# A change to a kernel

A Trainium2 kernel in raw Bass. Each change is traced through the code before it is run; then its result is given, and at the end why.

## The inputs

The reference program's inputs, by name, type and shape:

~~~text
x: float32 [1, 256, 512]
ctx_2048: float32 [1, 4096, 512]
L0_xattn_wq: float32 [512, 2048]
L0_xattn_wk: float32 [512, 512]
L0_xattn_wv: float32 [512, 512]
L0_xattn_wo: float32 [2048, 512]
L0_xattn_wk_ctx: float32 [512, 512]
L0_xattn_wv_ctx: float32 [512, 512]
L0_xattn_q_norm_w: float32 [128]
L0_xattn_k_norm_w: float32 [128]
L0_attn_W_in: float32 [2320, 512]
L0_attn_conv_w: float32 [1280, 4]
L0_attn_conv_b: float32 [1280]
L0_attn_dt_bias: float32 [16]
L0_attn_A_log: float32 [16]
L0_attn_D: float32 [16]
L0_attn_norm_weight: float32 [1024]
L0_attn_W_out: float32 [512, 1024]
L0_ffn_gate_w: float32 [512, 32]
L0_ffn_wg: float32 [32, 512, 192]
L0_ffn_wu: float32 [32, 512, 192]
L0_ffn_wd: float32 [32, 192, 512]
L0_ffn_sg: float32 [512, 384]
L0_ffn_su: float32 [512, 384]
L0_ffn_sd: float32 [384, 512]
~~~

## The kernel

This version passes the check below. Parts that the changes do not touch are left out, as marked.

~~~python
import numpy as np
import concourse.bass as bass
from concourse import mybir
F32 = mybir.dt.float32
F32R = mybir.dt.float32r
ALU = mybir.AluOpType
ACT = mybir.ActivationFunctionType
AX = mybir.AxisListType.X
P = 128
L, DM = 256, 512
TT = L // P
KD = DM // P
TC = 4096
NT = TC // P
NH, NKV, HD = 16, 4, 128
H2 = HD // 2
REP = NH // NKV
TK = TC + L
# ... lines 19 to 46 left out
NE, FE, TOPK, FS = 32, 192, 6, 384
NFS = FS // P
NFT = NFS + NE * FE // P
NRAW, NHL = 5, 5
# ... lines 51 to 56 left out
class Region:
    def __init__(self, nc, base, size):
        self.nc, self.base, self.size, self.used = nc, base, size, 0
    def take(self, name, shape, dtype=F32, parts=P):
        n = 4 * int(np.prod(shape))
        n = (n + 31) // 32 * 32
        assert self.used + n <= self.size, (name, self.used, n, self.size)
        t = self.nc.alloc_sbuf_tensor_at(name, [parts, *shape], dtype, offset=self.base + self.used)
        self.used += n
        return t
# ... lines 67 to 72 left out
    def wait_ge(self, sem, value):
        if self.seen.get(sem.name, 0) < value:
            self.seen[sem.name] = value
            self.e.wait_ge(sem, value)
class Plan:
    def __init__(self):
# ... lines 79 to 87 left out
        for i, c in enumerate(EARLY_CHUNKS):
# ... lines 89 to 122 left out
    def add(self, h, qt, c, bank=None):
        bank = self.next_bank() if bank is None else bank
# ... lines 125 to 145 left out
def build_program(nc, t):
    from contextlib import ExitStack
    ctx = ExitStack()
    with ctx:
# ... lines 150 to 159 left out
        bank = [ctx.enter_context(nc.psum_tensor(f"bank{i}", [P, 512], F32)) for i in range(8)]
# ... lines 161 to 164 left out
        ident = keep.take("ident", [P])
# ... lines 166 to 180 left out
        gate_w = keep.take("gate_w", [KD, NE])
# ... lines 182 to 188 left out
        xnT = front.take("xnT", [2, KD, L], F32R)
# ... lines 190 to 207 left out
        qT = [qreg.take("qT_hi", [NH, L], F32R), qreg.take("qT_lo", [NH, L], F32R)]
        late = [Region(nc, qreg.base + j * 4 * NH * L + 4 * (NH // 2) * L, 4 * (NH // 2) * L) for j in range(2)]
        k_self = [late[0].take(f"k_self{j}", [NKV, L], F32R) for j in range(2)]
# ... lines 211 to 215 left out
        pT = [[reg.take(f"pT_hi{i}", [512], F32R), reg.take(f"pT_lo{i}", [512], F32R)] for i, reg in enumerate([region["pt"]] * 3 + [sp_])]
# ... lines 217 to 224 left out
        outT = [Region(nc, region["q"].base + 16384 * j, 16384).take(f"outT{j}", [NH, L], F32R) for j in range(2)]
        head_out = [sp_.take(f"head_out{i}", [L]) for i in range(2)]
# ... lines 227 to 231 left out
        uT = m23.take("uT", [KD, L])
# ... lines 233 to 236 left out
        x_pad = m23.take("x_pad", [NCT, PAD + L])
        xc = m23.take("xc", [NCT, L])
# ... lines 239 to 249 left out
        conv_acc = [(ms if i < 2 else mv).take(f"conv_acc{i}", [L]) for i in range(4)]
# ... lines 251 to 254 left out
        g_m = [keep.take(f"g_m{i}", [P]) for i in range(2)]
        b_nat = keep.take("b_nat", [NS])
        junk = Region(nc, m23.base, 4096).take("junk", [DI])
        yT = Region(nc, m23.base + 4096, 8192).take("yT", [DI // P, L])
        ysum = keep.take("ysum", [TT, 1])
        yrs = keep.take("yrs", [TT, 1])
        rr = region["k"].again()
        e_raw = [rr.take(f"e_raw{i}", [3, 512]) for i in range(NRAW)]
        hq, hs = region["q"].again(), Region(nc, region["v"].base, 24576)
        fs = Region(nc, region["spare"].base, region["spare"].size)
        e_hl = [reg.take(f"e_hl{i}", [2, 3, 512], F32R) for i, reg in enumerate([hq, hq, hs, hs, fs])]
        over_xc = Region(nc, m23.base + 14464, 10240)
        fn = over_xc.take("fn", [TT, DM])
        fT = over_xc.take("fT", [KD, L])
        over_gate = Region(nc, m23.base + 24704, 8192)
        fT_hl = [over_gate.take("fT_hi", [KD, L], F32R), over_gate.take("fT_lo", [KD, L], F32R)]
        over_yT = Region(nc, m23.base, 8192)
        flat_c = [over_yT.take(f"flat_c{i}", [4 * L], parts=1) for i in range(2)]
        comb = region["s01"].again().take("comb", [NE, L])
# ... lines 274 to 279 stand in the diff
        cw = fs.take("cw", [TT, NE])
        csum = fs.take("csum", [TT, 1])
        crec = fs.take("crec", [TT, 1])
        cT = fs.take("cT", [L], parts=NE)
        consts = sem("consts")
        ln_stat, ln_rstd, ln_out, ln_turned = sem("ln_stat"), sem("ln_rstd"), sem("ln_out"), sem("ln_turned")
        w_ctx_in = wo_in = [sem(f"in_w_ctx_then_wo{k}") for k in range(KD)]
        first_in = [sem(f"in_first_then_e{s}") for s in range(BT)]
        ctx_in = [sem(f"in_ctx_then_e{i}") for i in range(NCR)]
        x_in, sides_in, w_raw_in = sem("in_x"), sem("in_sides"), sem("in_w_raw")
        k_out, v_out = [sem(f"out_k{i}") for i in range(2)], [sem(f"out_v{i}") for i in range(2)]
        self_out = sem("out_self")
        k_in, v_in = [sem(f"in_k{i}") for i in range(NPIECE)], [sem(f"in_v{i}") for i in range(NPIECE)]
        small_in, w_xb_in = sem("in_small"), sem("in_w_xb")
        w_xa_in, w_z_in, w_out_in = sem("in_w_xa"), sem("in_w_z"), sem("in_w_out")
        e_in, flat_in = ctx_in + first_in, [sem(f"in_flat{i}") for i in range(2)]
        ctx_total = [16 * (NBATCH // NCR)] * NCR + [16] * BT
        out_sent = sem("out_x")
        wc_hi, wc_lo, ctx_hi, ctx_lo, ctx_proj = sem("wc_hi"), sem("wc_lo"), sem("ctx_hi"), sem("ctx_lo"), sem("ctx_proj")
        ksq_done, kssq_done, krs_done, kn_done = sem("ksq"), sem("kssq"), sem("krs"), sem("kn")
        v_hi, v_lo, k_turned, ks_hi, ks_lo, k_tail = sem("v_hi"), sem("v_lo"), sem("k_turned"), sem("ks_hi"), sem("ks_lo"), sem("k_tail")
        w_hi, w_lo, xnT_hi, xnT_lo, rope_done = sem("w_hi"), sem("w_lo"), sem("xnT_hi"), sem("xnT_lo"), sem("rope_done")
        own_proj, own_sq, own_ssq, own_rs, own_nm, own_rot = (sem("own_" + n) for n in ("proj", "sq", "ssq", "rs", "nm", "rot"))
        own_turned, own_hi, own_lo, vself_hi, vself_lo = (sem("own_" + n) for n in ("turned", "hi", "lo", "vhi", "vlo"))
        scored, maxed, nmax, expd, pturned = sem("scored"), sem("maxed"), sem("nmax"), sem("expd"), sem("pturned")
        p_hi, p_lo, pv, inv, spread, rden_done = sem("p_hi"), sem("p_lo"), sem("pv"), sem("inv"), sem("spread"), sem("rden_done")
        ho, oT_hi, oT_lo = sem("ho"), sem("oT_hi"), sem("oT_lo")
        wo_hi_done, wo_lo_d, wo_lo_p, wo_done, x1 = sem("wo_hi_done"), sem("wo_lo_dve"), sem("wo_lo_pool"), sem("wo_done"), sem("x1")
        uT_done, ea_done, pads_w_out, zp, gated_z = (sem(n) for n in ("uT_done", "ea_done", "pads_w_out", "zp", "gated_z"))
        dt_mm, dtc, dt_exp, xp, xpad_done, conv, xc_done = (sem(n) for n in ("dt_mm", "dtc", "dt_exp", "xp", "xpad_done", "conv", "xc_done"))
        cs_done, gm_bt, gq, bnat_st, xt, xr = (sem(n) for n in ("cs_done", "gm_bt", "gq", "bnat_st", "xt", "xr"))
        dec_exp, drow, dsub_d, dsub_a, dec_e, dmask = (sem(n) for n in ("dec_exp", "drow", "dsub_dve", "dsub_act", "dec_e", "dmask"))
# ... lines 312 to 318 stand in the diff
        def step_of(i):
            return divmod(i - FIRST_OWN, 2)
        def ctx_arrived(b):
            return ctx_in[b % NCR], 16 * (b // NCR + (1 if b % NCR else 0))
# ... lines 323 to 330 stand in the diff
                port.wait_ge(*{0: (kn_done, NT - 1), 1: (kn_done, NT), 2: (v_lo, NT - 1), 6: (own_nm, NSTEP - TT), 7: (own_lo, NSTEP - TT)}[b])
            elif prev[0] == "chunk":
                port.wait_ge(maxed, prev[1] + 1)
            else:
                port.wait_ge(rden_done, prev[1] + 1)
        H15 = NH - 1
# ... lines 337 to 342 stand in the diff
            pe = Port(e)
            def three(dst, lhs, rhs, first=True, last=True):
                for m, (a, w) in enumerate(PRODUCTS):
                    done = e.matmul(dst, lhs(a), rhs(w), start=first and m == 0, stop=last and m == 2)
                return done
            def turn_rows(n, tt, src):
                b = 6 + tt
                for k in range(KD):
                    done = e.transpose(bank[b][:, k * P:(k + 1) * P], src[:, tt, k * P:(k + 1) * P], ident[:, :])
                done.then_inc(ln_turned, 1)
            def project(i):
                z = i % 2
                if i >= 2:
                    pe.wait_ge(kn_done, i - 1)
                    pe.wait_ge(v_lo, i - 1)
                for k in range(KD):
                    for n, (a, w) in enumerate(PRODUCTS):
                        pe.wait_ge((wc_hi, wc_lo)[w], k + 1)
                        pe.wait_ge((ctx_hi, ctx_lo)[a], i + 1)
# ... lines 362 to 365 left out
            def turn(i):
# ... lines 367 to 370 left out
                for g in range(NKV):
                    done = e.transpose(bank[tb][:, g * P:(g + 1) * P], k_normed[z][:, g * HD:(g + 1) * HD], ident[:, :])
                done.then_inc(k_turned, 1)
            def own_project(n):
# ... lines 375 to 382 left out
                for k in range(KD):
                    done = three(bank[6][:, :], lambda a: xnT[:, a, k, tt * P:(tt + 1) * P], lambda w: w_hl[c % 2][:, w, k, :],
                                 k == 0, k == KD - 1)
                done.then_inc(own_proj, 1)
            def own_turn(n):
# ... lines 388 to 393 left out
                for h in range(4):
                    done = e.transpose(bank[7][:, h * P:(h + 1) * P], normed[z][:, h * HD:(h + 1) * HD], ident[:, :])
# ... lines 396 to 410 left out
            def score(s):
                h, qt, c, b = plan.chunks[s]
                g, lo = h // REP, c * CH
                n = CH if c < NCHK - 1 else L
# ... lines 415 to 419 left out
                three(bank[b][:, 0:n], lambda a: qT[a][:, h, qt * P:(qt + 1) * P], lambda w: kT[:, w, lo:lo + n]).then_inc(scored, 1)
            def turn_weights(h, kk):
# ... lines 422 to 431 left out
                for i, (kt, qt) in enumerate([(kt, qt) for kt in (2 * kk, 2 * kk + 1) for qt in range(2)]):
                    pe.wait_ge(expd, plan.part_number[h, qt, plan.part_of(kt)] + 1)
                    done = e.transpose(bank[tb][:, i * P:(i + 1) * P], s_buf[2 * z + qt][:, kt * P:(kt + 1) * P], ident[:, :])
                done.then_inc(pturned, 1)
            def weigh(n):
# ... lines 437 to 448 left out
                for i, kt in enumerate((2 * kk, 2 * kk + 1)):
                    done = three(bank[5 + z][:, 0:L], lambda v: vN[:, v, kt, :], lambda p: ring[p][:, i * L:(i + 1) * L],
                                 kt == 0, kt == KTILES - 1)
                done.then_inc(pv, 1)
            def spread_sums(h):
# ... lines 454 to 456 left out
                e.matmul(bank[b][:, 0:L], ones[:, :], diag[h % 2][:, :, :].rearrange("p a b -> p (a b)"), start=True, stop=True).then_inc(spread, 1)
# ... lines 458 to 474 left out
            for tt in range(TT):
                wait_bank_after(pe, tt, None)
                for h in range(NH):
# ... lines 478 to 483 left out
                    for m, (a, w) in enumerate([(0, wo_hi), (0, wo_lo), (1, wo_hi)]):
# ... lines 485 to 509 left out
            for n, lo in enumerate(PAIRS):
# ... lines 511 to 521 left out
                for i in range(2):
                    ct = lo + i
                    for k in range(KD):
                        w = w_xb[:, k, (ct - 8) * P:(ct - 7) * P] if ct >= 8 else w_xa[:, k, ct * P:(ct + 1) * P]
                        done = e.matmul(bank[b][:, i * L:(i + 1) * L], w, uT[:, k, :], start=k == 0, stop=k == KD - 1)
# ... lines 527 to 537 left out
            e.transpose(bank[0][:, 0:P], xc[:, 8, 0:P], ident[:, :]).then_inc(gm_bt, 1)
            def x_rows(tt, c, bank_sem, bank_count):
# ... lines 540 to 542 left out
                for i in range(4):
                    done = e.transpose(bank[b][:, i * P:(i + 1) * P], xc[:, 4 * c + i, span], ident[:, :])
# ... lines 545 to 588 left out
            def turn_y(tt, c, bank_sem, bank_count):
# ... lines 590 to 592 left out
                for i in range(4):
                    done = e.transpose(bank[b][:, i * P:(i + 1) * P], y[:, tt, (4 * c + i) * P:(4 * c + i + 1) * P], ident[:, :])
# ... lines 595 to 602 left out
            def route_logits(tt):
                pe.wait_ge(fT_l, 2 * tt + 2)
                pe.wait_ge(small_in, 112)
                pe.wait_ge(yT_done, 2)
                for k in range(KD):
                    done = e.matmul(bank[3][:, tt * NE:(tt + 1) * NE], fT[:, k, tt * P:(tt + 1) * P], gate_w[:, k, :], start=k == 0, stop=k == KD - 1)
                done.then_inc(rl_ct, 1)
            turn_y(0, 0, dsub_a, 3)
            turn_y(0, 1, yrow, 1)
            pe.wait_ge(pads_w_out, 9)
            pe.wait_ge(xr, 8)
            project_y(0, 0)
            y_rows(1, 0, yrow, 4)
            y_rows(1, 1, dsub_d, 4)
            project_y(0, 1)
            turn_y(1, 0, dsub_a, 4)
            turn_y(1, 1, xds_off, 3)
            pe.wait_ge(xds_off, 4)
            project_y(1, 0)
            pe.wait_ge(ln_out, 5)
            pe.wait_ge(yrow, 6)
            turn_rows(4, 0, fn)
            project_y(1, 1)
            route_logits(0)
            pe.wait_ge(ln_out, 6)
            pe.wait_ge(yrow, 8)
# ... lines 629 to 650 stand in the diff
            for j in range(NFT):
# ... lines 652 to 660 stand in the diff
            for j in range(NFT - DOWN_LAG, NFT):
                down(j)
        def dve_program(e):
            dve = Port(e)
            def layernorm(n, tt, write_to):
                e.bn_stats(stats[:, tt, :], x_sb[:, tt, :]).then_inc(ln_stat, 1)
                dve.wait_ge(ln_stat, 3 * n + 1)
                e.bn_aggr(moments[:, tt, :], stats[:, tt, :]).then_inc(ln_stat, 1)
                dve.wait_ge(ln_stat, 3 * n + 2)
                e.tensor_scalar(shifted[:, tt, :], moments[:, tt, 1:2], 1e-5, None, ALU.add).then_inc(ln_stat, 1)
                dve.wait_ge(ln_rstd, n + 1)
                e.tensor_scalar(write_to[:, tt, :], x_sb[:, tt, :], moments[:, tt, 0:1], rstd[:, tt, :], ALU.subtract, ALU.mult).then_inc(ln_out, 1)
            def rest_of_k(i):
                slot, s, tb = (i // BT) % 2, i % BT, 4 + i % 2
                dve.wait_ge(ks_hi, i + 1)
                hi_at, lo_at = (k_stage[slot][:, :, j, s * P:(s + 1) * P] for j in range(2))
                e.scalar_tensor_tensor(out=lo_at, in0=bank[tb][:, :].rearrange("p (g t) -> p g t", g=NKV), scalar=k_w[:, 0:1], in1=hi_at,
                                       op0=ALU.mult, op1=ALU.subtract).then_inc(ks_lo, 1)
            def after(i):
# ... lines 680 to 683 left out
                e.tensor_scalar(k_ssq[z][:, :], k_ssq[z][:, :], 1.0 / HD, 1e-6, ALU.mult, ALU.add).then_inc(kssq_done, 1)
                dve.wait_ge(v_hi, i + 1)
                e.tensor_tensor(v_stage[slot][:, :, 1, s, :], bank[2 + z][:, :].rearrange("p (g d) -> p g d", g=NKV), v_stage[slot][:, :, 0, s, :],
                                ALU.subtract).then_inc(v_lo, 1)
                dve.wait_ge(krs_done, i + 1)
                e.tensor_tensor(heads(k_normed[z][:, :]), heads(bank[z][:, :]), per_head(k_rs[z][:, :]), ALU.mult).then_inc(kn_done, 1)
            def split_w(c):
                if c < NW:
                    z = c % 2
                    dve.wait_ge(w_hi, c + 1)
                    e.tensor_tensor(w_hl[z][:, 1], w_raw[:, :, :], w_hl[z][:, 0], ALU.subtract).then_inc(w_lo, 1)
            def own_split(n):
# ... lines 696 to 699 left out
                src = bank[7][:, :].rearrange("p (h t) -> p h t", h=4)
                hi, lo = (k_self[0][:, :, to], k_self[1][:, :, to]) if c == 0 else (qT[j][:, 4 * (c - 2):4 * (c - 1), to] for j in range(2))
                dve.wait_ge(own_hi, m + 1)
                e.tensor_tensor(lo, src, hi, ALU.subtract).then_inc(own_lo, 1)
            def own_rotate(n):
                c, tt, z = n // TT, n % TT, n % 2
                if c == 1:
                    dve.wait_ge(vself_hi, tt + 1)
                    e.tensor_tensor(v_self[1][:, tt, :], bank[6][:, :], v_self[0][:, tt, :], ALU.subtract).then_inc(vself_lo, 1)
# ... lines 709 to 714 left out
                e.tensor_scalar(ssq[z][:, :], ssq[z][:, :], 1.0 / HD, 1e-6, ALU.mult, ALU.add).then_inc(own_ssq, 1)
                dve.wait_ge(own_rs, m + 1)
                e.tensor_tensor(heads(normed[z][:, :]), heads(bank[6][:, :]), per_head(rs[z][:, :]), ALU.mult).then_inc(own_nm, 1)
                dve.wait_ge(own_nm, m + 1)
                dve.wait_ge(rope_done, 6 * (2 - j))
                for a, d in ((0, H2), (H2, 0)):
                    e.tensor_tensor(heads(turned[z][:, :])[:, :, a:a + H2], heads(normed[z][:, :])[:, :, d:d + H2],
                                    sin[:, a:a + H2].unsqueeze(1).to_broadcast([P, 4, H2]), ALU.mult).then_inc(own_rot, 1)
                e.tensor_tensor(heads(squares[z][:, :]), heads(normed[z][:, :]), cos.unsqueeze(1).to_broadcast([P, 4, HD]), ALU.mult).then_inc(own_rot, 1)
                dve.wait_ge(own_rot, 4 * m + 3)
                e.tensor_tensor(normed[z][:, :], turned[z][:, :], squares[z][:, :], ALU.add).then_inc(own_rot, 1)
            for k in range(KD):
                dve.wait_ge(wc_hi, k + 1)
                e.tensor_tensor(w_ctx[1][:, k], w_ctx_raw[:, k], w_ctx[0][:, k], ALU.subtract).then_inc(wc_lo, 1)
            for i in range(NT):
# ... lines 730 to 733 left out
                if i == 1:
                    for tt in range(TT):
                        dve.wait_ge(xnT_hi, tt + 1)
                        e.tensor_tensor(xnT[:, 1, :, tt * P:(tt + 1) * P], bank[6 + tt][:, :].rearrange("p (k t) -> p k t", k=KD),
                                        xnT[:, 0, :, tt * P:(tt + 1) * P], ALU.subtract).then_inc(xnT_lo, 1)
# ... lines 739 to 750 left out
            def evict(s):
# ... lines 752 to 762 left out
                if c < NCHK - 1:
                    e.tensor_scalar(s_buf[row][:, lo:lo + CH], bank[b][:, 0:CH], 1.0, None, ALU.mult, ALU.max,
                                    accum_out=chunk_max[row][:, c:c + 1]).then_inc(maxed, 1)
                else:
                    e.tensor_tensor_reduce(out=s_buf[row][:, lo:lo + L], in0=bank[b][:, 0:L], in1=causal[:, (1 - qt) * P:(3 - qt) * P], scale=1.0,
                                           scalar=MASKED, op0=ALU.add, op1=ALU.max, accum_out=chunk_max[row][:, c:c + 1]).then_inc(maxed, 1)
            def maximum(h, qt):
# ... lines 770 to 773 left out
                e.tensor_scalar(neg_max[row][:, :], row_max[row][:, :], -SCALE, None, ALU.mult).then_inc(nmax, 1)
            def invert_sums(h):
# ... lines 776 to 781 left out
                for qt in range(2):
                    e.tensor_scalar(diag[z][:, qt, :], ident[:, :], rden[z][:, qt, 0:1], None, ALU.mult).then_inc(inv, 1)
            def finish_head(h):
# ... lines 785 to 789 left out
                e.tensor_tensor(head_out[z][:, :], bank[5 + z][:, 0:L], rden_all[z][:, :], ALU.mult).then_inc(ho, 1)
            def rest_of_wo(i):
                if i % 2 == 0:
                    dve.wait_ge(wo_hi_done, i + 1)
                    e.tensor_tensor(wo_lo[:, i, :], wo_sb[:, i, :], wo_hi[:, i, :], ALU.subtract).then_inc(wo_lo_d, 1)
# ... lines 795 to 805 left out
            for h in range(NH):
                for kk in range(NPAIR):
# ... lines 808 to 812 left out
                    e.tensor_tensor(ring[1][:, :], bank[tb][:, :], ring[0][:, :], ALU.subtract).then_inc(p_lo, 1)
# ... lines 814 to 835 left out
            e.scalar_tensor_tensor(out=ac_, in0=v_, scalar=-1.0, in1=v_, op0=ALU.mult, op1=ALU.max).then_inc(dtc, 1)
            def softplus_steps():
# ... lines 838 to 842 left out
                yield e.tensor_tensor(s_, ex_, rl_, ALU.mult).then_inc(dtc, 1)
                dve.wait_ge(dtc, 5)
                yield e.tensor_tensor(s2_, s_, s_, ALU.mult).then_inc(dtc, 1)
                dve.wait_ge(dtc, 6)
                yield e.tensor_scalar(ac_, s2_, 1.0 / 17, None, ALU.mult).then_inc(dtc, 1)
                for n, q in enumerate(range(15, 2, -2)):
                    dve.wait_ge(dtc, 7 + n)
                    yield e.scalar_tensor_tensor(out=ac_, in0=ac_, scalar=1.0 / q, in1=s2_, op0=ALU.add, op1=ALU.mult).then_inc(dtc, 1)
                dve.wait_ge(dtc, 14)
                yield e.scalar_tensor_tensor(out=ac_, in0=ac_, scalar=1.0, in1=s_, op0=ALU.add, op1=ALU.mult).then_inc(dtc, 1)
                yield e.tensor_scalar(rl_, v_, 0.0, None, ALU.max).then_inc(dtc, 1)
                dve.wait_ge(dtc, 16)
                yield e.scalar_tensor_tensor(out=dt_, in0=ac_, scalar=2.0, in1=rl_, op0=ALU.mult, op1=ALU.add).then_inc(dtc, 1)
                dve.wait_ge(dtc, 17)
                dve.wait_ge(ea_done, 1)
                yield e.scalar_tensor_tensor(out=dA_, in0=dt_, scalar=-1.0, in1=ea2, op0=ALU.mult, op1=ALU.mult).then_inc(dtc, 1)
            softplus = softplus_steps()
            for n, lo in enumerate(PAIRS):
                dve.wait_ge(xpad_done, n + 1)
                dve.wait_ge(pads_w_out, 1)
                for j in range(DCONV):
                    for i in range(2):
                        ct, z = lo + i, 2 * (n % 2) + i
                        if j == 0:
                            if n >= 2:
                                dve.wait_ge(xc_done, 2 * (n - 2) + i + 1)
                            e.tensor_scalar(conv_acc[z][:, :], x_pad[:, ct, 0:L], conv_w[:, ct, 0:1], None, ALU.mult).then_inc(conv, 1)
                        else:
                            dve.wait_ge(conv, 8 * n + 2 * (j - 1) + i + 1)
                            e.scalar_tensor_tensor(out=conv_acc[z][:, :], in0=x_pad[:, ct, j:j + L], scalar=conv_w[:, ct, j:j + 1], in1=conv_acc[z][:, :],
                                                   op0=ALU.mult, op1=ALU.add).then_inc(conv, 1)
# ... lines 874 to 878 left out
            e.tensor_tensor(dec0[:, :], bank[5][:, 64:64 + MH], cs[:, 0, :], ALU.subtract).then_inc(cs_done, 1)
            for tt in range(TT):
                dve.wait_ge(gm_bt, tt + 1)
                e.tensor_tensor(g_m[tt][:, :], bank[6 + tt][:, 0:P], upto[:, :], ALU.mult).then_inc(gq, 1)
            def x_rows(tt, c):
                b, hh, cc = BANK_X[tt, c], slice(8 * c, 8 * c + 8), slice(c * 512, (c + 1) * 512)
                src = bank[b][:, :].rearrange("p (h d) -> p h d", h=8)
                dve.wait_ge(xt, NUM[tt, c] + 1)
                dve.wait_ge(dtc, 17)
                e.tensor_tensor(xdt[tt][:, hh, :], src, dtb[7][:, tt, hh].unsqueeze(2).to_broadcast([P, 8, MP]), ALU.mult).then_inc(xr, 1)
                dve.wait_ge(xp, 5)
                e.tensor_tensor(xD[:, tt, cc].rearrange("p (h d) -> p h d", h=8), src, d_all[:, hh].unsqueeze(2).to_broadcast([P, 8, MP]),
                                ALU.mult).then_inc(xr, 1)
            def decay_rows(tt, c):
# ... lines 893 to 895 left out
                for i in range(4):
                    done = e.tensor_scalar(decays[tt][:, h0 + i, :], bank[b][:, i * P:(i + 1) * P], cs[:, tt, h0 + i:h0 + i + 1], 0.0, ALU.subtract, ALU.min)
                done.then_inc(dsub_d, 1)
            def mask_rows(tt, c):
# ... lines 900 to 902 left out
                e.tensor_tensor(decays[tt][:, hh, :], decays[tt][:, hh, :], g_m[tt][:, :].unsqueeze(1).to_broadcast([P, 8, P]), ALU.mult).then_inc(dmask, 1)
            def y_rows(tt, c):
# ... lines 905 to 913 left out
                e.tensor_tensor(y[:, tt, cc], y[:, tt, cc], gate[:, tt, cc], ALU.mult).then_inc(yrow, 1)
# ... lines 915 to 920 left out
            def scale_of_y(tt):
                dve.wait_ge(ysq_done, tt + 1)
                e.tensor_scalar(ysum[:, tt, :], ysum[:, tt, :], 1.0 / DI, 1e-5, ALU.mult, ALU.add).then_inc(ys2, 1)
            def second_sum(tt):
                dve.wait_ge(yp, tt + 1)
                dve.wait_ge(yrs_done, tt + 1)
                e.scalar_tensor_tensor(out=x_sb[:, tt, :], in0=bank[4 + tt][:, :], scalar=yrs[:, tt, :], in1=x_sb[:, tt, :],
                                       op0=ALU.mult, op1=ALU.add).then_inc(x2, 1)
# ... lines 929 to 931 left out
            for c in range(2):
# ... lines 933 to 935 left out
                e.tensor_tensor(xds[:, c * 512:(c + 1) * 512].rearrange("p (h d) -> p h d", h=8), xdt[0][:, hh, :],
                                dec0[:, hh].unsqueeze(2).to_broadcast([P, 8, MP]), ALU.mult).then_inc(xds_off, 1)
# ... lines 938 to 946 left out
            for c in range(2):
# ... lines 948 to 950 left out
                e.tensor_tensor(xds[:, cc].rearrange("p (h d) -> p h d", h=8), bank[b][:, :].rearrange("p (h d) -> p h d", h=8),
                                ecs[:, hh].unsqueeze(2).to_broadcast([P, 8, MP]), ALU.mult).then_inc(xds_off, 1)
# ... lines 953 to 961 left out
            def rest_of_e(j):
                src, dst = e_raw[j % NRAW], e_hl[j % NHL]
                dve.wait_ge(e_hi, j + 1)
                e.tensor_tensor(dst[:, 1], src[:, :, :], dst[:, 0], ALU.subtract).then_inc(e_lo, 1)
            def tokens_turned(tt):
                src = bank[6 + tt][:, :].rearrange("p (k t) -> p k t", k=KD)
                sl = slice(tt * P, (tt + 1) * P)
                dve.wait_ge(fT_h, tt + 1)
                e.tensor_tensor(fT_hl[1][:, :, sl], src, fT_hl[0][:, :, sl], ALU.subtract).then_inc(fT_l, 1)
                e.tensor_copy(fT[:, :, sl], src).then_inc(fT_l, 1)
            dve.wait_ge(x2, 1)
            layernorm(4, 0, fn)
            rest_of_e(0)
            rest_of_e(1)
            tokens_turned(0)
            second_sum(1)
            dve.wait_ge(x2, 2)
            layernorm(5, 1, fn)
            tokens_turned(1)
            dve.wait_ge(sg_done, 1)
            dve.wait_ge(sent, 2)
            for tt in range(TT):
                e.max(top[:, tt, :], scores_x[:, tt, :]).then_inc(topk, 1)
            for tt in range(TT):
                dve.wait_ge(topk, 1 + tt)
                e.tensor_copy(top[:, tt, TOPK:8], scores_x[:, tt, NE:NE + 2]).then_inc(topk, 1)
            for tt in range(TT):
                dve.wait_ge(topk, 3 + tt)
                e.match_replace(replaced[:, tt, :], top[:, tt, :], scores_x[:, tt, :], -4.0).then_inc(topk, 1)
            for tt in range(TT):
                dve.wait_ge(topk, 5 + tt)
                e.tensor_scalar(replaced[:, tt, 0:NE], replaced[:, tt, 0:NE], -3.0, None, ALU.is_lt).then_inc(topk, 1)
            for tt in range(TT):
                dve.wait_ge(topk, 7 + tt)
                e.tensor_tensor(cw[:, tt, :], replaced[:, tt, 0:NE], scores_x[:, tt, 0:NE], ALU.mult).then_inc(topk, 1)
            for tt in range(TT):
                dve.wait_ge(topk, 9 + tt)
                e.reduce_sum(csum[:, tt, :], cw[:, tt, :], AX).then_inc(topk, 1)
            for tt in range(TT):
                dve.wait_ge(topk, 11 + tt)
                e.tensor_scalar(csum[:, tt, :], csum[:, tt, :], 1e-20, None, ALU.add).then_inc(topk, 1)
            for tt in range(TT):
                dve.wait_ge(topk, 13 + tt)
                e.reciprocal(crec[:, tt, :], csum[:, tt, :]).then_inc(topk, 1)
# ... lines 1006 to 1026 stand in the diff
        def act_program(e):
            act = Port(e)
            def split_ctx(i):
                b, s, z = i // BT, i % BT, i % 2
                if b == 0:
                    act.wait_ge(first_in[s], 16)
                else:
                    act.wait_ge(*ctx_arrived(b))
                if i >= 2:
                    act.wait_ge(ctx_proj, i - 1)
                e.copy(ctx_hl[z][:, 0], ctx_raw[b % NCR][:, s]).then_inc(ctx_hi, 1)
            def main_of_k(i):
                b, s, tb = i // BT, i % BT, 4 + i % 2
                slot = b % 2
                act.wait_ge(k_turned, i + 1)
                act.wait_ge(sides_in, 64)
                if b >= 2:
                    act.wait_ge(k_out[slot], 16 * (b // 2))
                e.activation(k_stage[slot][:, :, 0, s * P:(s + 1) * P], bank[tb][:, :].rearrange("p (g t) -> p g t", g=NKV), ACT.Copy,
# ... lines 1046 to 1132 left out
            for h in range(NH):
                z = h % 2
                for kk in range(NPAIR):
# ... lines 1136 to 1151 left out
                    if kk == SPREAD_AT:
                        act.wait_ge(spread, h + 1)
                        e.copy(rden_all[z][:, :], bank[plan.spread_bank[h]][:, 0:L]).then_inc(rden_done, 1)
# ... lines 1155 to 1166 left out
            def gate_z(tt, c):
                act.wait_ge(zp, 2 * tt + c + 1)
                e.activation(gate[:, tt, c * 512:(c + 1) * 512], bank[(3, 4)[c]][:, :], ACT.Silu).then_inc(gated_z, 1)
            gate_z(0, 0)
            gate_z(0, 1)
            for n, lo in enumerate(PAIRS):
                act.wait_ge(xp, n + 1)
                e.copy(x_pad[:, lo:lo + 2, PAD:], bank[n % 3][:, :].rearrange("p (c t) -> p c t", c=2)).then_inc(xpad_done, 1)
                for i in range(2):
                    act.wait_ge(conv, 8 * n + 7 + i)
                    e.activation(xc[:, lo + i, :], conv_acc[2 * (n % 2) + i][:, :], ACT.Silu, bias=conv_b[:, lo + i:lo + i + 1]).then_inc(xc_done, 1)
# ... lines 1178 to 1206 left out
                e.copy(state[:, c * 512:(c + 1) * 512], bank[(0, 2)[c]][:, :]).then_inc(bnat_st, 1)
            decay_rows(1, 0)
            decay_rows(1, 1)
            scale_of_y(0)
            scale_of_y(1)
            def main_of_e(j):
                act.wait_ge(e_in[j % NRAW], ctx_total[j % NRAW] + 16 * (j // NRAW + 1))
                if j >= NHL:
                    act.wait_ge(downed, j - NHL + 1)
                e.copy(e_hl[j % NHL][:, 0], e_raw[j % NRAW][:, :, :]).then_inc(e_hi, 1)
            def tokens_turned(tt):
                sl = slice(tt * P, (tt + 1) * P)
                act.wait_ge(ln_turned, 5 + tt)
                act.wait_ge(yrow, 8)
                e.copy(fT_hl[0][:, :, sl], bank[6 + tt][:, :].rearrange("p (k t) -> p k t", k=KD)).then_inc(fT_h, 1)
            main_of_e(0)
            main_of_e(1)
            tokens_turned(0)
            tokens_turned(1)
# ... lines 1226 to 1242 stand in the diff
            e.memset(ones[:, :], 1.0).then_inc(consts, 1)
            e.memset(causal[:, 0:2 * P], 0.0).then_inc(consts, 1)
            e.memset(causal[:, 2 * P:], MASKED).then_inc(consts, 1)
            e.memset(power[:, :], -0.5).then_inc(consts, 1)
            pool.wait_ge(consts, 5)
            e.affine_select(out=ident[:, :], in_=ident[:, :], compare_op=ALU.not_equal, fill=1.0, base=0, pattern=[[-1, P]],
                            channel_multiplier=1).then_inc(consts, 1)
            e.affine_select(out=upto[:, :], in_=ones[:, :], compare_op=ALU.is_ge, fill=0.0, base=0, pattern=[[1, P]],
                            channel_multiplier=-1).then_inc(consts, 1)
            e.affine_select(out=causal[:, P:2 * P], in_=causal[:, P:2 * P], compare_op=ALU.is_ge, fill=MASKED, base=0, pattern=[[-1, P]],
                            channel_multiplier=1).then_inc(consts, 1)
            pool.wait_ge(consts, 8)
            def inverse_std(n, tt):
                pool.wait_ge(ln_stat, 3 * n + 3)
                e.tensor_tensor(rstd[:, tt, :], shifted[:, tt, :], power[:, 0:1], ALU.pow).then_inc(ln_rstd, 1)
            def split_ctx(i):
                b, s, z = i // BT, i % BT, i % 2
                pool.wait_ge(ctx_hi, i + 1)
                e.tensor_tensor(ctx_hl[z][:, 1], ctx_raw[b % NCR][:, s], ctx_hl[z][:, 0], ALU.subtract).then_inc(ctx_lo, 1)
            def rope_tables(i):
# ... lines 1263 to 1265 left out
                for tt in range(TT):
                    e.tensor_tensor(rope[:, tt, j, 0, :], rope_raw[:, tt, 0, :], w, ALU.mult).then_inc(rope_done, 1)
                    for a, b in ((0, H2), (H2, 0)):
                        e.tensor_tensor(rope[:, tt, j, 1, a:a + H2], rope_raw[:, tt, 1, a:a + H2], w[:, b:b + H2], ALU.mult).then_inc(rope_done, 1)
# ... lines 1270 to 1286 left out
            def finish_head(h):
                pool.wait_ge(oT_hi, h + 1)
                e.tensor_tensor(outT[1][:, h, :], head_out[h % 2][:, :], outT[0][:, h, :], ALU.subtract).then_inc(oT_lo, 1)
            def rest_of_wo(i):
                if i % 2:
                    pool.wait_ge(wo_hi_done, i + 1)
                    e.tensor_tensor(wo_lo[:, i, :], wo_sb[:, i, :], wo_hi[:, i, :], ALU.subtract).then_inc(wo_lo_p, 1)
# ... lines 1294 to 1299 left out
            finish_head(H15)
            for i in range(NPAIR - WO_FROM, NH):
                rest_of_wo(i)
            for tt in range(TT):
                inverse_std(2 + tt, tt)
            e.memset(x_pad[:, :, 0:PAD], 0.0).then_inc(pads_w_out, 1)
            pool.wait_ge(w_out_in, 16)
            pool.wait_ge(small_in, 112)
            for k in range(DI // P):
                e.tensor_tensor(w_out[:, k, :], w_out[:, k, :], nw[:, k:k + 1].to_broadcast([P, DM]), ALU.mult).then_inc(pads_w_out, 1)
            for c in range(2):
                cc = slice(c * 512, (c + 1) * 512)
                pool.wait_ge(xds_off, c + 3)
                e.tensor_tensor(xD[:, 1, cc], xD[:, 1, cc], xds[:, cc], ALU.add).then_inc(xD1, 1)
            for tt in range(TT):
                pool.wait_ge(ys2, tt + 1)
                e.tensor_tensor(yrs[:, tt, :], ysum[:, tt, :], power[:, 0:1], ALU.pow).then_inc(yrs_done, 1)
            inverse_std(4, 0)
            inverse_std(5, 1)
# ... lines 1319 to 1347 stand in the diff
                if b < NBATCH:
                    if b >= NCR:
                        sp.wait_ge(ctx_lo, BT * (b - NCR + 1))
                    e.dma_start(ctx_raw[b % NCR][:, :, :, :], t["ctx"][:, b * BT:(b + 1) * BT]).then_inc(ctx_in[b % NCR], 16)
            def load_w(c):
                if c < NW:
                    if c:
                        sp.wait_ge(w_lo, c)
                    e.dma_start(w_raw[:, :, :], t["w_qkv"][:, c]).then_inc(w_raw_in, 16)
            def spill(b):
                slot = b % 2
                sp.wait_ge(ks_lo, BT * (b + 1))
                e.dma_start(k_spill[:, :, :, b * BATCH:(b + 1) * BATCH].rearrange("g l p t -> p g l t"),
                            k_stage[slot][:, :, :, :].bitcast(F32)).then_inc(k_out[slot], 16)
                sp.wait_ge(v_lo, BT * (b + 1))
                e.dma_start(v_spill[:, :, :, b * BT:(b + 1) * BT, :].rearrange("g l p t d -> p g l (t d)"),
                            v_stage[slot][:, :, :, :, :].bitcast(F32).rearrange("p g l t d -> p g l (t d)")).then_inc(v_out[slot], 16)
            def spill_self():
                sp.wait_ge(own_lo, TT)
# ... lines 1367 to 1392 left out
            e.dma_start(w_norm[:, 0, :], t["q_norm_w"].partition_broadcast(P)).then_inc(sides_in, 16)
            e.dma_start(w_norm[:, 1, :], t["k_norm_w"].partition_broadcast(P)).then_inc(sides_in, 16)
# ... lines 1395 to 1423 left out
            for h in range(NH):
# ... lines 1425 to 1440 left out
                if h == NH - 2:
# ... lines 1442 to 1444 left out
                    e.dma_start(dt_bias[:, :], t["dt_bias"].partition_broadcast(P)).then_inc(small_in, 16)
                    e.dma_start(a_log[:, :], t["a_log"].partition_broadcast(P)).then_inc(small_in, 16)
                    e.dma_start(d_all[:, :], t["d"].partition_broadcast(P)).then_inc(small_in, 16)
# ... lines 1448 to 1457 left out
            def load_e(j):
                if j < NFT:
                    if j >= NRAW:
                        sp.wait_ge(e_lo, j - NRAW + 1)
                    e.dma_start(e_raw[j % NRAW][:, :, :], t["experts"][j]).then_inc(e_in[j % NRAW], 16)
            def fetch_weights(q):
                if q < NE // 4:
                    sp.wait_ge(topk, 19)
                    if q >= 2:
                        sp.wait_ge(comb_done, q - 1)
                    e.dma_start(flat_c[q % 2][0:1, :].rearrange("o (e t) -> o e t", e=4), cT[4 * q:4 * q + 4, :]).then_inc(flat_in[q % 2], 16)
# ... lines 1469 to 1472 left out
            for j in range(NFT):
                if 1 <= j and j + 2 < NFT:
# ... lines 1475 to 1478 left out
                if j < NE // 4:
                    fetch_weights(j + 2)
            for tt in range(TT):
                sp.wait_ge(o_done, tt + 1)
# ... lines 1483 to 1504 left out
def laid_out(i):
# ... lines 1506 to 1523 left out
    def hidden(shared, experts):
        w = np.concatenate([shared[:, :], experts.transpose(1, 0, 2).reshape(DM, NE * FE)], 1)
        return w.reshape(KD, P, NFT, P).transpose(2, 1, 0, 3).reshape(NFT, P, 512)
    wd = np.concatenate([i["L0_ffn_sd"], i["L0_ffn_wd"].reshape(NE * FE, DM)], 0).reshape(NFT, P, DM)
    a["experts"] = np.stack([hidden(i["L0_ffn_sg"], i["L0_ffn_wg"]), hidden(i["L0_ffn_su"], i["L0_ffn_wu"]), wd], 2)
    inv_freq = (np.float32(1.0) / np.float32(10000.0) ** (np.arange(0, HD, 2, dtype=np.float32) / np.float32(HD))).astype(np.float32)
    freqs = np.outer(np.arange(L, dtype=np.float32), inv_freq).astype(np.float32)
# ... lines 1531 to 1534 left out
def kernel(**inputs):
# ... lines 1536 to 1547 left out
    return np.ascontiguousarray(np.asarray(got).transpose(1, 0, 2).reshape(1, L, DM))
~~~

## The check

Each version is built for the chip and then run in the instruction-level simulator with its race detector on. The run must end, and the outputs must be finite and agree with the reference within bounds. A version can fail by a data race, a semaphore race, a deadlock, NaN or inf, wrong values, a read of memory that it has not written, or a refusal by the build. The simulator fills memory that was never written with NaN and refuses most reads of bytes that still belong to an earlier tile. The race detector takes semaphore waits and drains, with what follows from them, as order. Queue order serves between TensorE's matmuls and transposes, except in the row-tile case below; on another engine it does not order a compute instruction's write after an earlier compute instruction's read, whatever the distance. It also counts as data races, when nothing orders them, two engines on one PSUM bank and 32-partition quadrant, reads included; two matmuls from different row tiles of one tiling mode into one bank and quadrant; and two Pool instructions in which different Q7 cores both read or both write the same 16 partitions, the cores being counted from each operand's start partition. A wait on an engine's compute instruction covers its earlier compute instructions. Most reads of SBUF or PSUM bytes last written under another tensor's name are refused, padding included.

## Change 1, to the kernel above

~~~diff
--- before.py
+++ after.py
@@ -274,6 +274,7 @@
         fp = region["pt"].again()
         hid = [[fp.take(f"hid{i}_{j}", [L]) for j in range(2)] for i in range(2)]
         act_hl = [[fp.take(f"act{i}_{j}", [L], F32R) for j in range(2)] for i in range(3)]
+        up_w = [fp.take(f"up_w{i}", [L]) for i in range(2)]
         scores_x = fs.take("scores_x", [TT, NE + 2])
         replaced = fs.take("replaced", [TT, NE + 2])
         top = fs.take("top", [TT, 8])
@@ -312,7 +313,7 @@
         xds_off, st_yo, ydiag, yrow, xD1 = (sem(n) for n in ("xds_off", "st_yo", "ydiag", "yrow", "xD1"))
         y_turned, yT_done, ysq_done, ys2, yrs_done, yp, x2 = (sem(n) for n in ("y_turned", "yT_done", "ysq_done", "ys2", "yrs_done", "yp", "x2"))
         fT_h, fT_l, rl_ct, sg_done, sent, topk = (sem(n) for n in ("fT_h", "fT_l", "rl_ct", "sg_done", "sent", "topk"))
-        e_hi, e_lo, upped, silu, weighted, prod, act_hi, act_lo, downed, comb_done, o_done = (
+        e_hi, e_lo, upped, silu, up_weighted, prod, act_hi, act_lo, downed, comb_done, o_done = (
             sem(n) for n in ("e_hi", "e_lo", "upped", "silu", "weighted", "prod", "act_hi", "act_lo", "downed", "comb_done", "o_done"))
         def own_index(n):
             return n if n < TT else n - TT
@@ -323,8 +324,6 @@
         def expert_parts(j):
             f0 = (j - NFS) * P
             return (f0 // FE, (f0 + H2) // FE)
-        def mults(j):
-            return sum(1 if len(set(expert_parts(i))) == 1 else 2 for i in range(NFS, j + 1))
         def wait_bank_after(port, b, what):
             prev = plan.before(b, what) if what else plan.bank_history[b][-1]
             if prev is None:
@@ -337,6 +336,7 @@
         BANK_X = {(0, 0): 2, (0, 1): 5, (1, 0): 7, (1, 1): 4}
         BANK_DEC = {(0, 0): (1, 3), (0, 1): (4, 6), (1, 0): (5, 1), (1, 1): (7, 0)}
         BANK_Y = {(0, 0): 3, (0, 1): 6, (1, 0): 6, (1, 1): 7}
+        GATE_UP = ((0, 1), (2, 3), (6, 7))
         NUM = {(0, 0): 0, (0, 1): 1, (1, 0): 2, (1, 1): 3}
         v_, ex_, den2_, s_, s2_, ac_, rl_, dt_, dA_ = (d[:, :, :] for d in dtb)
         def pe_program(e):
@@ -629,22 +629,25 @@
             turn_rows(5, 1, fn)
             route_logits(1)
             def up(j):
-                b, w = j % 3, e_hl[j % NHL]
+                w = e_hl[j % NHL]
                 pe.wait_ge(e_lo, j + 1)
                 pe.wait_ge(fT_l, 4)
                 if j >= 3:
                     pe.wait_ge(prod, j - 2)
                 else:
                     pe.wait_ge(yT_done, 4)
-                for m in range(2):
+                    if j == 1:
+                        pe.wait_ge(sg_done, 1)
+                for m, b in enumerate(GATE_UP[j % 3]):
                     for k in range(KD):
-                        done = three(bank[b][:, m * L:(m + 1) * L], lambda a: w[:, a, m, k * P:(k + 1) * P], lambda x: fT_hl[x][:, k, :], k == 0, k == KD - 1)
-                done.then_inc(upped, 1)
+                        done = three(bank[b][:, 0:L], lambda a: w[:, a, m, k * P:(k + 1) * P], lambda x: fT_hl[x][:, k, :], k == 0, k == KD - 1)
+                    done.then_inc(upped, 1)
             def down(j):
                 w = e_hl[j % NHL]
                 pe.wait_ge(act_lo, j + 1)
                 if j == 0:
                     pe.wait_ge(x2, 2)
+                    pe.wait_ge(topk, 19)
                 for tt in range(TT):
                     done = three(bank[4 + tt][:, :], lambda a: act_hl[j % 3][a][:, tt * P:(tt + 1) * P], lambda d: w[:, d, 2, :], j == 0, j == NFT - 1)
                 done.then_inc(downed, 1)
@@ -652,9 +655,9 @@
                 up(j)
                 if j == 0:
                     pe.wait_ge(topk, 18)
-                    pe.wait_ge(fT_l, 2)
+                    pe.wait_ge(x2, 2)
                     for tt in range(TT):
-                        done = e.transpose(bank[6][0:NE, tt * P:(tt + 1) * P], cw[:, tt, :], ident[:, :])
+                        done = e.transpose(bank[4][0:NE, tt * P:(tt + 1) * P], cw[:, tt, :], ident[:, :])
                     done.then_inc(rl_ct, 1)
                 if j >= DOWN_LAG:
                     down(j - DOWN_LAG)
@@ -1006,21 +1009,44 @@
             for tt in range(TT):
                 dve.wait_ge(topk, 15 + tt)
                 e.tensor_scalar(cw[:, tt, :], cw[:, tt, :], crec[:, tt, :], None, ALU.mult).then_inc(topk, 1)
+            def weigh_up(j):
+                if j < NFS:
+                    return
+                ex0, ex1 = expert_parts(j)
+                src = bank[GATE_UP[j % 3][1]][:, 0:L]
+                dve.wait_ge(upped, 2 * j + 2)
+                dve.wait_ge(comb_done, ex1 // 4 + 1)
+                if ex0 == ex1:
+                    done = e.tensor_tensor(up_w[j % 2][:, :], src, comb[:, ex0, :], ALU.mult)
+                else:
+                    for p0, ex in ((0, ex0), (H2, ex1)):
+                        done = e.tensor_tensor(up_w[j % 2][p0:p0 + H2, :], src[p0:p0 + H2, :], comb[p0:p0 + H2, ex, :], ALU.mult)
+                done.then_inc(up_weighted, 1)
+            def gate_up(j):
+                z = j % 2
+                dve.wait_ge(silu, j + 1)
+                if j >= NFS:
+                    dve.wait_ge(up_weighted, j - NFS + 1)
+                    up_half = up_w[z][:, :]
+                else:
+                    dve.wait_ge(upped, 2 * j + 2)
+                    up_half = bank[GATE_UP[j % 3][1]][:, 0:L]
+                e.tensor_tensor(hid[z][1][:, :], hid[z][0][:, :], up_half, ALU.mult).then_inc(prod, 1)
+            def rest_of_act(j):
+                dve.wait_ge(act_hi, j + 1)
+                e.tensor_tensor(act_hl[j % 3][1][:, :], hid[j % 2][1][:, :], act_hl[j % 3][0][:, :], ALU.subtract).then_inc(act_lo, 1)
             rest_of_e(2)
             for j in range(NFT):
+                weigh_up(j)
+                if j:
+                    rest_of_act(j - 1)
+                gate_up(j)
+                if j == 0:
+                    dve.wait_ge(rl_ct, 3)
+                    e.tensor_copy(cT[:, :], bank[4][0:NE, 0:L]).then_inc(topk, 1)
                 if 1 <= j and j + 2 < NFT:
                     rest_of_e(j + 2)
-                b, z = j % 3, j % 2
-                if j >= NFS:
-                    dve.wait_ge(weighted, mults(j))
-                else:
-                    dve.wait_ge(silu, j + 1)
-                e.tensor_tensor(hid[z][1][:, :], hid[z][0][:, :], bank[b][:, L:2 * L], ALU.mult).then_inc(prod, 1)
-                dve.wait_ge(act_hi, j + 1)
-                e.tensor_tensor(act_hl[j % 3][1][:, :], hid[z][1][:, :], act_hl[j % 3][0][:, :], ALU.subtract).then_inc(act_lo, 1)
-                if j == 0:
-                    dve.wait_ge(rl_ct, 3)
-                    e.tensor_copy(cT[:, :], bank[6][0:NE, 0:L]).then_inc(topk, 1)
+            rest_of_act(NFT - 1)
             dve.wait_ge(downed, NFT)
             for tt in range(TT):
                 e.tensor_tensor(fn[:, tt, :], x_sb[:, tt, :], bank[4 + tt][:, :], ALU.add).then_inc(o_done, 1)
@@ -1226,17 +1252,23 @@
             act.wait_ge(rl_ct, 2)
             e.activation(scores_x[:, :, 0:NE], bank[3][:, 0:TT * NE].rearrange("p (t e) -> p t e", t=TT), ACT.Sigmoid).then_inc(sg_done, 1)
             main_of_e(2)
-            for j in range(NFT):
-                if 1 <= j and j + 2 < NFT:
-                    main_of_e(j + 2)
-                act.wait_ge(upped, j + 1)
+            def silu_of(j):
+                act.wait_ge(upped, 2 * j + 1)
                 if j >= 2:
-                    act.wait_ge(act_lo, j - 1)
-                e.activation(hid[j % 2][0][:, :], bank[j % 3][:, 0:L], ACT.Silu).then_inc(silu, 1)
+                    act.wait_ge(prod, j - 1)
+                e.activation(hid[j % 2][0][:, :], bank[GATE_UP[j % 3][0]][:, 0:L], ACT.Silu).then_inc(silu, 1)
+            def main_of_act(j):
                 act.wait_ge(prod, j + 1)
                 if j >= 3:
                     act.wait_ge(downed, j - 2)
                 e.copy(act_hl[j % 3][0][:, :], hid[j % 2][1][:, :]).then_inc(act_hi, 1)
+            for j in range(NFT):
+                silu_of(j)
+                if j:
+                    main_of_act(j - 1)
+                if j + 3 < NFT:
+                    main_of_e(j + 3)
+            main_of_act(NFT - 1)
         def pool_program(e):
             pool = Port(e)
             e.memset(ident[:, :], 0.0).then_inc(consts, 1)
@@ -1319,29 +1351,9 @@
             pool.wait_ge(yp, 2)
             for i in range(2):
                 e.memset(scores_x[:, :, NE + i:NE + i + 1], -1.0 - i).then_inc(sent, 1)
-            for j in range(NFT):
-                if j >= NFS:
-                    sg = hid[j % 2][0]
-                    ex0, ex1 = expert_parts(j)
-                    pool.wait_ge(silu, j + 1)
-                    pool.wait_ge(comb_done, max(ex0, ex1) // 4 + 1)
-                    if ex0 == ex1:
-                        if j > NFS:
-                            pool.wait_ge(weighted, mults(j - 1))
-                        e.tensor_tensor(sg[:, :], sg[:, :], comb[:, ex0, :], ALU.mult).then_inc(weighted, 1)
-                    else:
-                        pool.wait_ge(comb_done, min(j, NE // 4))
-                        for i, (p0, ex) in enumerate(((0, ex0), (H2, ex1))):
-                            if mults(j) - 2 + i:
-                                pool.wait_ge(weighted, mults(j) - 2 + i)
-                            e.tensor_tensor(sg[p0:p0 + H2, :], sg[p0:p0 + H2, :], comb[p0:p0 + H2, ex, :], ALU.mult).then_inc(weighted, 1)
-                if j < NE // 4:
-                    pool.wait_ge(flat_in[j % 2], 16 * (j // 2 + 1))
-                    if j:
-                        pool.wait_ge(comb_done, j)
-                    if j >= NFS:
-                        pool.wait_ge(weighted, mults(j))
-                    e.partition_broadcast(comb[:, 4 * j:4 * j + 4, :].rearrange("p e t -> p (e t)"), flat_c[j % 2][0:1, :]).then_inc(comb_done, 1)
+            for q in range(NE // 4):
+                pool.wait_ge(flat_in[q % 2], 16 * (q // 2 + 1))
+                e.partition_broadcast(comb[:, 4 * q:4 * q + 4, :].rearrange("p e t -> p (e t)"), flat_c[q % 2][0:1, :]).then_inc(comb_done, 1)
         def sp_program(e):
             sp = Port(e)
             def load_ctx(b):
~~~

### Trace

1. The hunks, in order.
   - `up_w` adds two [256] fp32 tensors in `fp`.
   - The handle `weighted` becomes `up_weighted`.
   - `mults` is removed.
   - `GATE_UP` gives bank pairs (0,1), (2,3), (6,7).
   - `up` writes two banks and increments `upped` twice. It waits `sg_done` at j=1.
   - `down(0)` waits `topk` 19.
   - The `cw` transpose moves from bank 6 to bank 4, under `x2` 2.
   - DVE gains `weigh_up`, `gate_up` and `rest_of_act`, and `rest_of_act` runs one trip late.
   - ACT is reordered: `silu_of(j)`, `main_of_act(j-1)`, `main_of_e(j+3)`.
   - Pool keeps only eight broadcasts. Its waits on `silu`, `weighted` and `comb_done` go.

2. Space. `hid` takes 4 x 1024 = 4096 bytes, `act_hl` 6 x 1024 = 6144 and `up_w` 2 x 1024 = 2048. The total is 12288. The passing code takes three `pT` pairs of 4096 from `region["pt"]`, which is also 12288. The region therefore holds the new tensors, with zero slack shown.

3. Earlier tenants of `up_w`'s bytes. The first write is `weigh_up(3)`. Before it DVE has waited for `silu` 3 and `act_hi` 2 (covering earlier ACT work), `upped` 8 (earlier PE work) and `comb_done` 1 (earlier Pool work). Old compute users are behind those waits. Each `up_w` slot is written under its own name before `gate_up` reads it.

4. Numbers. NFS=3 and NFT=51. `expert_parts(3)`=(0,0), (4)=(0,1), (5)=(1,1), (9)=(4,4), (50)=(31,31). The waits `ex1 // 4 + 1` are 1 at j=3, 2 at j=9 and 8 at j=50. Exactly eight broadcasts occur. `up_weighted` waits run from 1 to 48, one increment per j. In the split case only the second half increments, and a wait on it covers the first. The product silu(gate) x (up x weight) equals the old result up to rounding.

5. Does `up` enter a bank still in use? Trips 0 to 2 wait `yT_done` 4 and `fT_l` 4. Banks 0, 1 and 2 were already entered under `yT_done` 4. `up(0)` now enters bank 1 without `e_lo` 2, but `rest_of_e(1)` precedes the `fT_l` 4 instruction on DVE. Bank 3's logits are read by the sigmoid, and `pe.wait_ge(sg_done, 1)` stands before `up(1)`. Banks 6 and 7 are read by both `tokens_turned` functions. `fT_l` 4 is DVE's last such read and itself follows `fT_h` 2. All six entries are ordered.

6. Reuse and collisions. `up(3)` waits `prod` 1, which `gate_up(0)` raises after `silu` 1, so both readers of pair 0 are finished. For j>=3, `gate_up` waits on `up_weighted`, so `prod` also covers the PSUM read in `weigh_up`. ACT reads the gate bank at `upped` 2j+1 while PE writes the other bank of the pair. DVE reads that other bank only at 2j+2. The Trainium skill's PSUM page makes bank x quadrant the collision unit, and the two engines hold different banks.

7. Bank 4. `second_sum(0)` and `second_sum(1)` finish before `x2` 2, which the transposes now await. DVE copies under `rl_ct` 3 and raises `topk` 19, and `down(0)` awaits 19. Its first matmul starts a fresh accumulation. The 18 `topk` increments before the copy are unchanged, so 19 still names the copy.

8. DVE write-after-read on its own queue. `gate_up(j)` overwrites `hid[j%2][1]`, which `rest_of_act(j-2)` read. Is that only queue order? At trip j, `rest_of_act(j-1)` waits `act_hi` j. That follows ACT's wait for `prod` j, raised by `gate_up(j-1)`, which is later on DVE than `rest_of_act(j-2)`. At j=2, `act_hi` 2 implies `prod` 2, which covers `rest_of_act(0)`. ACT's own read is covered by `act_hi` j-1. The suspicion fails.

9. `up_w[j%2]` is overwritten by `weigh_up(j)` after `gate_up(j-2)` read it. `rest_of_act(j-2)` waited `act_hi` j-1, hence `prod` j-1, hence that read. At j=5 this is `prod` 4, raised by `gate_up(3)`. `hid[j%2][0]` is rewritten by ACT under `prod` j-1, the same reader. Both are ordered.

10. `act_hl[j%3][0]` keeps its `downed` wait, and `[1]` is written after `act_hi`. `main_of_e(j+3)` for j>=2 waits `downed` j-1. `main_of_e(3)` now comes right after `silu_of(0)`. That follows `upped` 1, hence `fT_l` 4 and `x2` 2, so the Mamba-stage work is past. `main_of_e(4)` is later still.

11. Deadlock trial.
   - ACT trip j waits `upped` 2j+1. `up(j)` needs `e_lo` j+1, from `rest_of_e(j)` at DVE trip j-2, fed by `main_of_e(j)` at ACT trip j-3. All are earlier.
   - DOWN_LAG is not printed. With 2, `down(j-3)` before `up(j)` needs `act_lo` j-2, made at DVE trip j-2. With 1, `act_lo` j-1 comes at trip j-1.
   - For `main_of_e(5)` at ACT trip 2, `downed` 1 needs `act_lo` 1, from DVE trip 1.
   - `topk` 19 needs `silu` 1 and `rl_ct` 3 but not `act_hi` 1, so `main_of_e(3)` cannot hold it.
   - The ends match: `main_of_e(50)` at j=47, `rest_of_e(50)` at j=48, `rest_of_act(50)` after the loop. `down(50)` is satisfied.

12. SP and the weights. `fetch_weights(j+2)` stays. Fetch 7 is issued at SP trip 5, long before the eighth count is needed at j=45. The load lines inside that loop are left out. The printed `load_e` waits on `e_lo`, which still advances each trip.

13. Pool. Broadcast q no longer waits for `comb_done` q. Outputs are separate `comb` rows. `flat_c` alternates, and fetch q waits `comb_done` q-1, so broadcast q-2 has read its slot. `flat_in[0]` counts 16, 32, 48, 64, and fetch 2 is issued only after the first wait on it has passed. Could different Q7 cores meet on one partition block? All broadcasts use start partition 0 on both operands, so core counting is identical. The GPSIMD page's warning about cross-core reads needs a consumer Pool instruction, and the multiplications have moved to DVE under `comb_done`. This spot closes with the least margin, since the broadcast's core use rests on the check's counting rule.

14. Legality. `weigh_up` takes one PSUM and one SBUF input. The split half starts at partition 64 for source, `comb` and output. `gate_up` with `up_w` has two SBUF inputs, both starting at partition 0, so the different-quadrant hang does not apply. Pool touches no PSUM.

15. Weighing. No printed line leaves an access or a count open. The riskiest new accesses are the DVE overwrites of `hid[z][1]` and `up_w`, closed by `dve.wait_ge(act_hi, j + 1)` in `rest_of_act` through ACT's `prod` wait. Residual doubt lies in the consecutive broadcasts and the unprinted SP lines. The forecast is a pass.

Verdict before the run: it passes the check (chance of passing: 84 in 100).

### Result

The version passed the check. It also gave the right result on a Trainium2 chip.

## Why change 1 passed

A near version failed with a data race:

~~~text
PsumBankConflict: PSUM bank conflict (core 0): DVE READ(bank0) and the earlier Activation READ(bank0) both use PSUM bank 0, partitions 0-31, and nothing orders them: the earlier instruction is Activation instruction #680 and engine DVE is only synchronized with Activation instructions through #678.
Prior Instruction I-12199 : ACT Activation wait:S[upped]>=4 out=[dt.float32@hid1_0_214_set:[[256, 128], [1, 256]]] in=[dt.float32@bank0_set:[[512, 128], [1, 256]], 0, 1, 0] func=ActivationFunctionType.Silu  update:S[silu]++1
[cut]
~~~

From that version to this one (the hunks that bear on the fault; 4 others are left out):

~~~diff
--- before.py
+++ after.py
@@ -337,4 +337,5 @@
         BANK_DEC = {(0, 0): (1, 3), (0, 1): (4, 6), (1, 0): (5, 1), (1, 1): (7, 0)}
         BANK_Y = {(0, 0): 3, (0, 1): 6, (1, 0): 6, (1, 1): 7}
+        GATE_UP = ((0, 1), (2, 3), (6, 7))
         NUM = {(0, 0): 0, (0, 1): 1, (1, 0): 2, (1, 1): 3}
         v_, ex_, den2_, s_, s2_, ac_, rl_, dt_, dA_ = (d[:, :, :] for d in dtb)
@@ -636,8 +637,10 @@
                 else:
                     pe.wait_ge(yT_done, 4)
-                for m in range(2):
+                    if j == 1:
+                        pe.wait_ge(sg_done, 1)
+                for m, b in enumerate(GATE_UP[j % 3]):
                     for k in range(KD):
-                        done = three(bank[b][:, m * L:(m + 1) * L], lambda a: w[:, a, m, k * P:(k + 1) * P], lambda x: fT_hl[x][:, k, :], k == 0, k == KD - 1)
-                done.then_inc(upped, 1)
+                        done = three(bank[b][:, 0:L], lambda a: w[:, a, m, k * P:(k + 1) * P], lambda x: fT_hl[x][:, k, :], k == 0, k == KD - 1)
+                    done.then_inc(upped, 1)
             def down(j):
                 w = e_hl[j % NHL]
@@ -1010,6 +1014,6 @@
                     return
                 ex0, ex1 = expert_parts(j)
-                src = bank[j % 3][:, L:2 * L]
-                dve.wait_ge(upped, j + 1)
+                src = bank[GATE_UP[j % 3][1]][:, 0:L]
+                dve.wait_ge(upped, 2 * j + 2)
                 dve.wait_ge(comb_done, ex1 // 4 + 1)
                 if ex0 == ex1:
@@ -1026,5 +1030,6 @@
                     up_half = up_w[z][:, :]
                 else:
-                    up_half = bank[j % 3][:, L:2 * L]
+                    dve.wait_ge(upped, 2 * j + 2)
+                    up_half = bank[GATE_UP[j % 3][1]][:, 0:L]
                 e.tensor_tensor(hid[z][1][:, :], hid[z][0][:, :], up_half, ALU.mult).then_inc(prod, 1)
             def rest_of_act(j):
@@ -1249,8 +1254,8 @@
             main_of_e(2)
             def silu_of(j):
-                act.wait_ge(upped, j + 1)
+                act.wait_ge(upped, 2 * j + 1)
                 if j >= 2:
                     act.wait_ge(prod, j - 1)
-                e.activation(hid[j % 2][0][:, :], bank[j % 3][:, 0:L], ACT.Silu).then_inc(silu, 1)
+                e.activation(hid[j % 2][0][:, :], bank[GATE_UP[j % 3][0]][:, 0:L], ACT.Silu).then_inc(silu, 1)
             def main_of_act(j):
                 act.wait_ge(prod, j + 1)
~~~

The easiest break is in `weigh_up(j)`. DVE reads the up product without waiting for `silu`, while ACT may still be reading the gate product. `src = bank[GATE_UP[j % 3][1]][:, 0:L]` keeps it right, because ACT reads `bank[GATE_UP[j % 3][0]]`. At j=3 that is bank 1 against bank 0.

The near version used `src = bank[j % 3][:, L:2 * L]` after `dve.wait_ge(upped, j + 1)`. Its message names ACT's read under `upped>=4` into `hid1_0`, which is `silu_of(3)` on bank 0. The DVE read is not printed; it is likely `weigh_up(3)`, the first that multiplies from PSUM without a `silu` wait. Disjoint columns did not help.

The deciding rule is one PSUM bank and 32-partition quadrant for two engines, reads included. It comes from the message, the check and the Trainium skill's PSUM page, which reports wrong data from colliding reads on the chip.

The kernel before the change was protected by `dve.wait_ge(silu, j + 1)` or `dve.wait_ge(weighted, mults(j))` ahead of its DVE read. PE's refill is held by `pe.wait_ge(prod, j - 2)`, which covers both readers.

The trace in hindsight. The forecast was right, and step 6 decided it: gate and up products sit in different banks, so ACT and DVE need no mutual order there. Step 11 rested on the unprinted value of `DOWN_LAG`, and tried 2 and 1. Step 12 rested on load lines left out of the SP loop. The pass settles both for the simulator, along with step 13's doubt about consecutive broadcasts. The chip run gave the right result, so it showed no harm there either. Step 15 ranked the overwrites of `hid[z][1]` and `up_w` as riskiest. Their closing chain recounts correctly, but the near run shows the bank split to be the sharper risk. The trace named no fault.

To carry over. When an engine's PSUM read is moved ahead of the wait that followed another engine's read, compare bank numbers and quadrants for the same trip, not columns. If the bank is shared, look for a wait between the two readers.
